# A change to a kernel

A Trainium2 kernel in raw Bass. Each change is traced through the code before it is run; then its result is given, and at the end why.

## The inputs

From the reference program:

~~~python
kernel_name = 'mk_seq_postln_d1_jaxref_r4_f4245a'
_drawn_inputs = setup_inputs
def setup_inputs(seed: int=0):
    np.random.seed(seed)
    _w = jnp.asarray
    def _L0_attn_setup():
        import jax, jax.numpy as jnp
        import numpy as np
        HIDDEN = 1024
        NUM_HEADS = 32
        HEAD_DIM = HIDDEN // NUM_HEADS
        B, S = (2, 256)
        def _alibi_slopes(n):
            start = 2.0 ** (-2.0 ** (-(np.log2(n) - 3)))
            return np.array([start ** (i + 1) for i in range(n)], dtype=np.float32)
        key = jax.random.key(seed)
        k1, k2, k3, k4 = jax.random.split(key, 4)
        hidden_states = jax.random.normal(k1, (B, S, HIDDEN), jnp.float32)
        Wq = jax.random.normal(k2, (HIDDEN, HIDDEN), jnp.float32) * 0.02
        Wkv = jax.random.normal(k3, (HIDDEN, 2 * HEAD_DIM), jnp.float32) * 0.02
        Wo = jax.random.normal(k4, (HIDDEN, HIDDEN), jnp.float32) * 0.02
        return {'hidden_states': hidden_states, 'Wq': Wq, 'Wkv': Wkv, 'Wo': Wo}
    _L0_attn_in = _L0_attn_setup()
    def _L0_ffn_setup():
        import jax, jax.numpy as jnp
        import numpy as np
        RANKS = (8, 16, 32, 64)
        TOPK = 1
        SCALING = 1.0 / 4
        key = jax.random.key(seed)
        ks = jax.random.split(key, 7)
        D_IN, D_OUT, MAX_R, N_RANKS = (1024, 1024, 64, len(RANKS))
        B_, S_ = (4, 512)
        return {'hidden_states': jax.random.normal(ks[0], (B_, S_, D_IN), jnp.float32), 'W': jax.random.normal(ks[1], (D_OUT, D_IN), jnp.float32) * 0.02, 'b': jax.random.normal(ks[2], (D_OUT,), jnp.float32) * 0.02, 'A': jax.random.normal(ks[3], (MAX_R, D_IN), jnp.float32) * 0.02, 'B': jnp.zeros((D_OUT, MAX_R), jnp.float32) + jax.random.normal(ks[4], (D_OUT, MAX_R), jnp.float32) * 0.02, 'gate_w': jax.random.normal(ks[5], (N_RANKS, D_IN), jnp.float32) * 0.02, 'gate_b': jax.random.normal(ks[6], (N_RANKS,), jnp.float32) * 0.02}
    _L0_ffn_in = _L0_ffn_setup()
    _d = {'L0_attn_hidden_states': _L0_attn_in['hidden_states'], 'L0_attn_Wq': _L0_attn_in['Wq'], 'L0_attn_Wkv': _L0_attn_in['Wkv'], 'L0_attn_Wo': _L0_attn_in['Wo'], 'L0_ffn_W': _L0_ffn_in['W'], 'L0_ffn_b': _L0_ffn_in['b'], 'L0_ffn_A': _L0_ffn_in['A'], 'L0_ffn_B': _L0_ffn_in['B'], 'L0_ffn_gate_w': _L0_ffn_in['gate_w'], 'L0_ffn_gate_b': _L0_ffn_in['gate_b']}
    _x0 = _d['L0_attn_hidden_states']
    _d['L0_attn_hidden_states'] = jax.random.normal(jax.random.fold_in(jax.random.key(seed), 1), (2, 2048, 1024), dtype=_x0.dtype)
    del _x0
    return _d
def setup_inputs(seed=0):
    import zlib
    import numpy as np
    out = dict(_drawn_inputs(seed))
    spreads = {}
    factors = {'L0_ffn_b': 3.406, 'L0_ffn_gate_b': 23.337}
    for name, (base, spread) in spreads.items():
        noise = np.random.default_rng([zlib.crc32(name.encode()), seed]).standard_normal(out[name].shape)
        drawn = base * np.exp(spread * noise) if base else spread * noise
        out[name] = jnp.asarray(drawn.astype(out[name].dtype))
    for name, factor in factors.items():
        out[name] = (out[name] * factor).astype(out[name].dtype)
    return out
~~~

## The kernel

This version passes the check below. Parts that the changes do not touch are left out, as marked.

~~~python
from contextlib import ExitStack
import numpy as np
import concourse.bass as bass
from concourse import mybir
ALU = mybir.AluOpType
ACT = mybir.ActivationFunctionType
AX = mybir.AxisListType
F32 = mybir.dt.float32
F32R = mybir.dt.float32r
BF16 = mybir.dt.bfloat16
I32 = mybir.dt.int32
P = 128
B, T, D = 2, 2048, 1024
NH, DH = 32, 32
DC = D // P
GH = P // DH
HG = NH // GH
QB = 512
NSEG = T // QB
QT = QB // P
# ... lines 21 to 26 stand in the diff
RM = max(RANKS)
WX = D + RM + NRK
WCH = WX // 3
NTT = B * T // P
DIST0 = NSEG * QT - QT
# ... lines 32 to 34 left out
def ktiles(s):
    return QT * (s + 1)
TILES_B = HG * GH * sum(ktiles(s) for s in range(NSEG))
STEPS_B = TILES_B // GH
def tiles_before(s, u):
    return HG * GH * sum(ktiles(x) for x in range(s)) + u * (GH * ktiles(s))
def steps_before(s, u):
    return HG * sum(ktiles(x) for x in range(s)) + u * ktiles(s)
# ... lines 43 to 96 left out
        def sem(name):
            return ctx.enter_context(nc.semaphore(name))
# ... lines 99 to 105 left out
def attention(nc, sb, pb, sem, slopes, xb, wq_v, wkv, att, slope_rows, ident):
    with ExitStack() as ctx:
# ... lines 108 to 143 left out
        ps_a = [pb(ctx, f"ps_a{i}", [P, QB]) for i in range(2)]
# ... lines 145 to 187 stand in the diff
        def walk(eng, prologue, unit_step, epilogue):
            with eng.Fori(0, B) as b:
                prologue(b)
                for s in range(NSEG):
                    more = s + 1 < NSEG
# ... lines 193 to 202 left out
        def ahead(s, u, d, const):
# ... lines 204 to 209 stand in the diff
            sp.dma_start(wkv_raw[:], wkv.rearrange("(c p) m -> p c m", p=P)).then_inc(wkv_in, 16)
            sp.wait_ge(vec_c, 2 * NH + 3 + QT)
            sp.dma_start(slope_rows, slope_row[:].bitcast(F32)).then_inc(rows_out, 16)
            sp.wait_ge(rows_out, 16)
# ... lines 214 to 239 stand in the diff
                load_x(b, 0)
                for u in range(2):
                    load_wq(b, 0, u)
                    stack_q(b, 0, u, u, b * TILES_B)
                put_shift(b, 0, 0, 0)
            def step(b, s, u, const, plan):
# ... lines 246 to 251 left out
                for what, arg in plan:
                    if what == "R" and arg == 4:
                        store_before(unit_no(b, s, u))
                    if what == "QE":
                        s2, u2 = ahead(s, u, 2, const)
                        stack_q(b, s2, u2, parity(s, const + 2), b * TILES_B + tiles_before(s, u))
                    if what == "C":
                        s1, u1 = ahead(s, u, 1, const)
                        put_shift(b, s1, u1, parity(s, const + 1))
# ... lines 261 to 267 stand in the diff
            nc.gpsimd.memset(identb[:], 0.0).then_inc(pool_c, 1)
            nc.gpsimd.memset(maskb[:], 0.0).then_inc(pool_c, 1)
            nc.gpsimd.memset(maskt[:], 0.0).then_inc(pool_c, 1)
            nc.gpsimd.memset(ones[:], 1.0).then_inc(pool_c, 1)
            nc.gpsimd.iota(dist_i[:], [[P, DIST0 + QT]], base=-P * DIST0, channel_multiplier=1).then_inc(pool_c, 1)
            pool.wait_ge(pool_c, 6)
            nc.gpsimd.iota(kpos_i[3 * DH:KR], [[1, T]], base=0, channel_multiplier=0).then_inc(pool_c, 1)
            pool.wait_ge(pool_c, 7)
            for m in (ident, identb):
                nc.gpsimd.affine_select(out=m[:], in_=m[:], compare_op=ALU.not_equal, fill=1.0, base=0,
                                        pattern=[[-1, P]], channel_multiplier=1).then_inc(pool_c, 1)
            nc.gpsimd.affine_select(out=maskb[:], in_=maskb[:], compare_op=ALU.is_ge, fill=MASKED, base=0,
                                    pattern=[[-1, P]], channel_multiplier=1).then_inc(pool_c, 1)
            nc.gpsimd.affine_select(out=maskt[:], in_=maskt[:], compare_op=ALU.is_ge, fill=MASKED, base=0,
# ... lines 282 to 288 stand in the diff
                    split_wq(b, 0, u)
            def step(b, s, u, const, plan):
                for what, arg in plan:
                    if what == "WS":
                        split_wq(b, *ahead(s, u, 2, const))
            walk(pool, prologue, step, lambda b: None)
        @block.scalar
# ... lines 296 to 312 stand in the diff
                    split_x(b, 0, j)
# ... lines 314 to 316 left out
            def step(b, s, u, const, plan):
                g = unit_no(b, s, u)
                for what, arg in plan:
# ... lines 320 to 325 left out
                    if what == "S":
                        k, h = arg
# ... lines 328 to 342 stand in the diff
                return alibi_c[:, bass.ds((u * GH + h) * (DIST0 + QT) + DIST0 + dist_tiles, 1)]
# ... lines 344 to 347 left out
        def _(dve):
# ... lines 349 to 369 left out
            nc.vector.tensor_tensor(wkvl[:, :, 3 * DH:P], wkv_raw[:, :, DH:2 * DH],
# ... lines 371 to 429 stand in the diff
                    split_x(b, 0, j)
# ... lines 431 to 460 left out
        def _(pe):
# ... lines 462 to 464 left out
            pe.wait_ge(vec_c, VEC_C)
# ... lines 466 to 475 stand in the diff
            def three(ps, wh, wl, mh, ml, start, stop):
                nc.tensor.matmul(ps, wh, mh, start=start, stop=False)
                nc.tensor.matmul(ps, wh, ml, start=False, stop=False)
# ... lines 479 to 492 stand in the diff
                                               ident[3 * DH:P, 3 * DH:P])
                last.then_inc(vt_ps, 1)
# ... lines 495 to 502 stand in the diff
            def scores_for_max(b, s, u, i, chunk, buf):
# ... lines 504 to 520 stand in the diff
                    turn_x(b, 0, j, b * UB)
                project_kv(b, 0)
# ... lines 523 to 536 stand in the diff
                buf = parity(s, const)
                i = 0
                for what, arg in plan:
# ... lines 540 to 543 left out
                    if what == "VT":
# ... lines 545 to 571 stand in the diff
# ... lines 572 to 574 left out
                        last.then_inc(s_full, 1)
                    if what == "PV":
# ... lines 577 to 586 stand in the diff
                                                        prob[slot][:, h, c0:], start=k == 0,
                                                        stop=k == ktiles(s) - 1)
                        last.then_inc(pv_done, 1)
            walk(pe, prologue, step, lambda b: None)
def feed_forward(nc, sb, pb, sem, xt, ot, wo_v, w_v, bias, la, lb, gate_w, gate_b, att, ident):
    with ExitStack() as ctx:
# ... lines 593 to 613 left out
        stat = [sb(ctx, f"stat{i}", [P, 2, 6], F32) for i in range(2)]
        mv = [sb(ctx, f"mv{i}", [P, 2], F32) for i in range(2)]
        var = [sb(ctx, f"var{i}", [P, 1], F32) for i in range(2)]
        root = [sb(ctx, f"root{i}", [P, 1], F32) for i in range(2)]
        inv = [sb(ctx, f"inv{i}", [P, 1], F32) for i in range(2)]
        sq = [sb(ctx, f"sq{i}", [P, 1], F32) for i in range(2)]
        half = [sb(ctx, f"half{i}", [P, 1], F32) for i in range(2)]
        rstd = [sb(ctx, f"rstd{i}", [P, 1], F32) for i in range(2)]
# ... lines 622 to 628 left out
# ... lines 629 to 634 stand in the diff
        raw_in = [sem(f"raw_in{i}") for i in range(2)]
# ... lines 636 to 664 stand in the diff
            prologue()
            with eng.Fori(0, NTT // QT - 1) as a:
                for j in range(QT):
                    step(a * QT + j, a, j, True, True)
            for j in range(QT):
# ... lines 670 to 676 stand in the diff
            return ps[:].rearrange("p a (k r) -> p (a k) r", r=P)
# ... lines 678 to 683 stand in the diff
            sp.dma_start(bias_b[:], bias.partition_broadcast(P)).then_inc(const_in, 16)
            sp.dma_start(gate_bb[:], gate_b.partition_broadcast(P)).then_inc(const_in, 16)
            for c in range(RAW):
                if c >= 2:
                    sp.wait_ge(raw_lo, c - 1)
                raw = z_sb[c % 2]
                if c < DC:
                    sp.dma_start(raw[:], wo_v[c]).then_inc(raw_in[c % 2], 16)
                elif c < 2 * DC:
                    sp.dma_start(raw[:], w_v[c - DC]).then_inc(raw_in[c % 2], 16)
                elif c == 2 * DC:
                    sp.dma_start(raw[0:RM], la).then_inc(raw_in[c % 2], 16)
                    sp.dma_start(raw[RM:RM + NRK], gate_w).then_inc(raw_in[c % 2], 16)
                else:
# ... lines 698 to 708 stand in the diff
                load_at(0, 0, 0)
                load_x(0)
                load_at(1, 0, 1)
            def step(n, a, j, has_next, has_after):
                if has_next:
# ... lines 714 to 720 stand in the diff
                sp.wait_ge(o_out[par], 16 * NTT // 2)
        @block.gpsimd
        def _(pool):
            nc.gpsimd.iota(col_i[:], [[1, RM]], base=-RANKS[0], channel_multiplier=0).then_inc(f_c, 1)
            for r in range(NRK - 1):
# ... lines 726 to 733 stand in the diff
        @block.scalar
        def _(act):
            for c in range(RAW):
                if c < DC:
                    act.wait_ge(raw_in[c % 2], 16 * (c // 2 + 1))
                    nc.scalar.activation(woh[:, c], z_sb[c % 2][:], ACT.Copy).then_inc(raw_hi, 1)
                else:
                    act.wait_ge(raw_ps, c - DC + 1)
                    src = turned(ps_t if c % 2 else ps_y)
                    if c < 2 * DC:
                        o = c - DC
                        nc.scalar.activation(wth[:, :, o * P:(o + 1) * P], src, ACT.Copy).then_inc(raw_hi, 1)
                    elif c == 2 * DC:
                        nc.scalar.activation(wth[:, :, D:WX], src[:, :, 0:RM + NRK], ACT.Copy).then_inc(raw_hi, 1)
                    else:
# ... lines 749 to 770 stand in the diff
                take_root(1, n)
            walk(act, prologue, step)
        @block.vector
        def _(dve):
# ... lines 775 to 791 left out
            dve.wait_ge(f_c, NRK)
            nc.vector.tensor_copy(col[:], col_i[:]).then_inc(f_c, 1)
# ... lines 794 to 800 stand in the diff
            def norm(i, n, src, dst, done):
# ... lines 802 to 871 stand in the diff
# ... lines 872 to 877 left out
        def _(pe):
            for c in range(DC, RAW):
# ... lines 880 to 882 left out
                for k in range(DC):
# ... lines 884 to 886 left out
                    elif c == 2 * DC:
                        last = nc.tensor.transpose(dst[:, 0:RM + NRK], raw[0:RM + NRK, k * P:(k + 1) * P],
                                                   ident[0:RM + NRK, 0:RM + NRK])
                    else:
                        last = nc.tensor.transpose(dst[0:RM], raw[:, k * RM:(k + 1) * RM], ident[:])
# ... lines 892 to 900 stand in the diff
                    for c in range(HG):
                        first, end = c == 0, c == HG - 1
                        nc.tensor.matmul(ps, ath[par][:, c], woh[:, c, cols], start=first, stop=False)
                        nc.tensor.matmul(ps, ath[par][:, c], wol[:, c, cols], start=False, stop=False)
                        last = nc.tensor.matmul(ps, atl[par][:, c], woh[:, c, cols], start=False, stop=end)
                last.then_inc(y_ps, 1)
            def second_product(n, p):
                ps = ps_z[:, p, 0:WCH]
                for c in range(DC):
# ... lines 910 to 913 left out
                    last = nc.tensor.matmul(ps, htl[:, c], wth[:, c, piece(p)], start=False, stop=False,
# ... lines 915 to 940 stand in the diff
# ... lines 941 to 944 left out
                last.then_inc(z_ps, 1)
# ... lines 946 to 948 left out
def kernel(**inputs):
# ... lines 950 to 953 left out
    for name in _INS:
        a = np.ascontiguousarray(inputs[name])
        arrays[f"in_{name}"] = a
        args.append(nc.dram_tensor(f"in_{name}", a.shape, mybir.dt.from_np(a.dtype), kind="ExternalInput").ap())
# ... lines 958 to 961 left out
~~~

## The check

Each version is built for the chip and then run in the instruction-level simulator with its race detector on. The run must end, and the outputs must be finite and agree with the reference within bounds. A version can fail by a data race, a semaphore race, a deadlock, NaN or inf, wrong values, a read of memory that it has not written, or a refusal by the build. The simulator fills memory that was never written with NaN and refuses most reads of bytes that still belong to an earlier tile.

## Change 1, to the kernel above

~~~diff
--- before.py
+++ after.py
@@ -21,6 +21,7 @@
 SCALE = DH ** -0.5
 EPS = 1e-5
 MASKED = -1.0e30
+START = 1
 KR = 3 * DH + 1
 RANKS = (8, 16, 32, 64)
 NRK = len(RANKS)
@@ -145,43 +146,47 @@
         ps_o = pb(ctx, "ps_o", [P, QB])
         ps_sum = pb(ctx, "ps_sum", [P, QB])
         ps_m = pb(ctx, "ps_m", [P, QB])
+        counters = []
+        def counter(name):
+            counters.append(sem(name))
+            return counters[-1]
         pool_c = sem("pool_c")
         vec_c = sem("vec_c")
         pe_c = sem("pe_c")
         rows_out = sem("rows_out")
         wkv_in = sem("wkv_in")
         went_on = sem("went_on")
-        x_in = sem("x_in")
-        wq_in = sem("wq_in")
-        xt_ps = sem("xt_ps")
-        xh_done = sem("xh_done")
-        xl_done = sem("xl_done")
-        kv_ps = sem("kv_ps")
-        kv_hi = sem("kv_hi")
-        kv_lo = sem("kv_lo")
-        kv_done = sem("kv_done")
-        vt_ps = sem("vt_ps")
-        vt_done = sem("vt_done")
-        wqh_done = sem("wqh_done")
-        wql_done = sem("wql_done")
-        q_ps = sem("q_ps")
-        qh_done = sem("qh_done")
-        ql_done = sem("ql_done")
-        q_in = sem("q_in")
-        c_max = sem("c_max")
-        c_vec = sem("c_vec")
-        c_ps = sem("c_ps")
-        c_out = sem("c_out")
-        c_in = sem("c_in")
-        o_copied = sem("o_copied")
-        r_done = sem("r_done")
-        at_done = sem("at_done")
-        at_out = sem("at_out")
-        s_full = sem("s_full")
-        e_done = sem("e_done")
-        a_full = sem("a_full")
-        a_done = sem("a_done")
-        pv_done = sem("pv_done")
+        x_in = counter("x_in")
+        wq_in = counter("wq_in")
+        xt_ps = counter("xt_ps")
+        xh_done = counter("xh_done")
+        xl_done = counter("xl_done")
+        kv_ps = counter("kv_ps")
+        kv_hi = counter("kv_hi")
+        kv_lo = counter("kv_lo")
+        kv_done = counter("kv_done")
+        vt_ps = counter("vt_ps")
+        vt_done = counter("vt_done")
+        wqh_done = counter("wqh_done")
+        wql_done = counter("wql_done")
+        q_ps = counter("q_ps")
+        qh_done = counter("qh_done")
+        ql_done = counter("ql_done")
+        q_in = counter("q_in")
+        c_max = counter("c_max")
+        c_vec = counter("c_vec")
+        c_ps = counter("c_ps")
+        c_out = counter("c_out")
+        c_in = counter("c_in")
+        o_copied = counter("o_copied")
+        r_done = counter("r_done")
+        at_done = counter("at_done")
+        at_out = counter("at_out")
+        s_full = counter("s_full")
+        e_done = counter("e_done")
+        a_full = counter("a_full")
+        a_done = counter("a_done")
+        pv_done = counter("pv_done")
         QDMA = 3 * GH + 1
         VEC_C = 2 * NH + 3 + QT + 8
         UB = NSEG * HG
@@ -204,6 +209,11 @@
             return (s, u + d) if const + d < HG else (s + 1, const + d - HG)
         def unit_no(b, s, u):
             return b * UB + (HG * s) + u
+        with nc.Block() as start:
+            @start.sync
+            def _(sp):
+                for c in counters:
+                    sp.sem_inc(c, START)
         block = ctx.enter_context(nc.Block())
         @block.sync
         def _(sp):
@@ -214,26 +224,26 @@
             def last_row(buf):
                 return qst[buf][3 * DH:KR].bitcast(F32)
             def load_x(b, s):
-                sp.wait_ge(xt_ps, DC * (b * NSEG + s))
+                sp.wait_ge(xt_ps, START + DC * (b * NSEG + s))
                 sp.dma_start(xs[:], xb[b, s]).then_inc(x_in, 16)
             def load_wq(b, s, u):
-                sp.wait_ge(wql_done, unit_no(b, s, u))
+                sp.wait_ge(wql_done, START + unit_no(b, s, u))
                 sp.dma_start(wq_raw[:], wq_v[u]).then_inc(wq_in, 16)
             def stack_q(b, s, u, buf, old_tiles):
                 g = unit_no(b, s, u)
-                sp.wait_ge(s_full, old_tiles)
-                sp.wait_ge(qh_done, g + 1)
-                sp.wait_ge(ql_done, g + 1)
+                sp.wait_ge(s_full, START + old_tiles)
+                sp.wait_ge(qh_done, START + g + 1)
+                sp.wait_ge(ql_done, START + g + 1)
                 sp.dma_start(last_row(buf), slope_rows[bass.ds(u * GH, GH)].rearrange("(a h) t -> a h t", a=1)).then_inc(q_in, 16)
                 for h in range(GH):
                     for row, src in ((0, qh), (1, qh), (2, ql)):
                         sp.dma_start(qst[buf][row * DH:(row + 1) * DH, h].bitcast(F32),
                                      src[h * DH:(h + 1) * DH].bitcast(F32)).then_inc(q_in, 16)
             def put_shift(b, s, u, buf):
-                sp.wait_ge(c_out, unit_no(b, s, u) + 1)
+                sp.wait_ge(c_out, START + unit_no(b, s, u) + 1)
                 sp.dma_start(last_row(buf), shift_t[:].bitcast(F32)).then_inc(c_in, 16)
             def store_before(g):
-                sp.wait_ge(at_done, g)
+                sp.wait_ge(at_done, START + g)
                 sp.dma_start(att[g - 1].rearrange("t p q -> p t q"),
                              at_sb[:].rearrange("p (t q) -> p t q", t=QT)).then_inc(at_out, 16)
             def prologue(b):
@@ -261,7 +271,7 @@
             def epilogue(b):
                 store_before(b * UB + UB)
             walk(sp, prologue, step, epilogue)
-            sp.wait_ge(at_out, 16 * B * UB)
+            sp.wait_ge(at_out, START + 16 * B * UB)
         @block.gpsimd
         def _(pool):
             nc.gpsimd.memset(ident[:], 0.0).then_inc(pool_c, 1)
@@ -282,7 +292,7 @@
                                     pattern=[[1, P]], channel_multiplier=-1).then_inc(pool_c, 1)
             def split_wq(b, s, u):
                 g = unit_no(b, s, u)
-                pool.wait_ge(wqh_done, g + 1)
+                pool.wait_ge(wqh_done, START + g + 1)
                 nc.gpsimd.tensor_tensor(wql[:], wq_raw[:], wqh[:].bitcast(F32), ALU.subtract).then_inc(wql_done, 1)
             def prologue(b):
                 for u in range(2):
@@ -296,17 +306,17 @@
         def _(act):
             def split_x(b, s, j):
                 n = DC * (b * NSEG + s) + j
-                act.wait_ge(xt_ps, n + 1)
+                act.wait_ge(xt_ps, START + n + 1)
                 nc.scalar.activation(xh[:, j], ps_m[:], ACT.Copy).then_inc(xh_done, 1)
             def split_wq(b, s, u):
                 g = unit_no(b, s, u)
-                act.wait_ge(wq_in, 16 * (g + 1))
-                act.wait_ge(q_ps, g)
+                act.wait_ge(wq_in, START + 16 * (g + 1))
+                act.wait_ge(q_ps, START + g)
                 nc.scalar.activation(wqh[:], wq_raw[:], ACT.Copy).then_inc(wqh_done, 1)
             def take_q(b, s, u):
                 g = unit_no(b, s, u)
-                act.wait_ge(q_ps, g + 1)
-                act.wait_ge(q_in, 16 * QDMA * g)
+                act.wait_ge(q_ps, START + g + 1)
+                act.wait_ge(q_in, START + 16 * QDMA * g)
                 nc.scalar.activation(qh[:], ps_m[:], ACT.Copy, scale=SCALE).then_inc(qh_done, 1)
             def prologue(b):
                 for j in range(DC):
@@ -328,15 +338,15 @@
                         c0 = max(0, k - QT * s) * P
                         slot = parity_of(steps_before(s, const) + k)
                         bank = parity_of(tiles_before(s, const) + GH * k + h)
-                        act.wait_ge(s_full, b * TILES_B + tiles_before(s, u) + GH * k + h + 1)
+                        act.wait_ge(s_full, START + b * TILES_B + tiles_before(s, u) + GH * k + h + 1)
                         if h == 0:
                             early = s == 0 and const == 0 and k < 3
-                            act.wait_ge(pv_done, b * STEPS_B + (0 if early else steps_before(s, u) + k - 2))
+                            act.wait_ge(pv_done, START + b * STEPS_B + (0 if early else steps_before(s, u) + k - 2))
                         nc.scalar.activation(prob[slot][:, h, c0:], ps_s[bank][:, c0:], ACT.Exp,
                                              bias=alibi_of(u, h, k - QT * s)).then_inc(e_done, 1)
                     if what == "OE":
-                        act.wait_ge(pv_done, b * STEPS_B + steps_before(s, u) + ktiles(s))
-                        act.wait_ge(at_done, g)
+                        act.wait_ge(pv_done, START + b * STEPS_B + steps_before(s, u) + ktiles(s))
+                        act.wait_ge(at_done, START + g)
                         nc.scalar.activation(o_sb[:], ps_o[:], ACT.Copy).then_inc(o_copied, 1)
                         nc.scalar.activation(s_sb[:], ps_sum[:], ACT.Copy).then_inc(o_copied, 1)
             def alibi_of(u, h, dist_tiles):
@@ -371,59 +381,59 @@
                                     wkvh[:, :, 3 * DH:P].bitcast(F32), ALU.subtract).then_inc(vec_c, 1)
             def split_x(b, s, j):
                 n = DC * (b * NSEG + s) + j
-                dve.wait_ge(xh_done, n + 1)
+                dve.wait_ge(xh_done, START + n + 1)
                 nc.vector.tensor_tensor(xl[:, j], ps_m[:], xh[:, j].bitcast(F32), ALU.subtract).then_inc(xl_done, 1)
             def take_kv(b, s):
                 sg = b * NSEG + s
                 cols = slice(s * QB, (s + 1) * QB)
-                dve.wait_ge(kv_ps, sg + 1)
+                dve.wait_ge(kv_ps, START + sg + 1)
                 if s == 0:
-                    dve.wait_ge(pv_done, b * STEPS_B)
+                    dve.wait_ge(pv_done, START + b * STEPS_B)
                 nc.vector.tensor_copy(kexp[0:3 * DH, cols], ps_m[0:3 * DH]).then_inc(kv_hi, 1)
                 nc.vector.tensor_copy(vt_sb[3 * DH:P], ps_m[3 * DH:P]).then_inc(kv_hi, 1)
-                dve.wait_ge(kv_hi, 2 * (sg + 1))
+                dve.wait_ge(kv_hi, START + 2 * (sg + 1))
                 nc.vector.tensor_tensor(kexp[DH:2 * DH, cols], ps_m[DH:2 * DH], kexp[DH:2 * DH, cols].bitcast(F32),
                                         ALU.subtract).then_inc(kv_lo, 1)
-                dve.wait_ge(kv_lo, sg + 1)
+                dve.wait_ge(kv_lo, START + sg + 1)
                 nc.vector.tensor_copy(kmax[0:3 * DH, cols], kexp[0:3 * DH, cols].bitcast(F32)).then_inc(kv_done, 1)
             def take_v(b, s):
                 sg = b * NSEG + s
-                dve.wait_ge(vt_ps, sg + 1)
+                dve.wait_ge(vt_ps, START + sg + 1)
                 nc.vector.tensor_copy(val[:, s * QT:(s + 1) * QT], ps_m[:, 0:QT * DH].rearrange(
                     "p (t d) -> p t d", t=QT)).then_inc(vt_done, 1)
             def take_q(b, s, u):
                 g = unit_no(b, s, u)
-                dve.wait_ge(qh_done, g + 1)
-                dve.wait_ge(q_in, 16 * QDMA * g)
+                dve.wait_ge(qh_done, START + g + 1)
+                dve.wait_ge(q_in, START + 16 * QDMA * g)
                 nc.vector.scalar_tensor_tensor(ql[:], ps_m[:], SCALE, qh[:].bitcast(F32), ALU.mult,
                                                ALU.subtract).then_inc(ql_done, 1)
             def maximum(b, s, u, i, chunk):
                 h, t, c, cols = chunk
-                dve.wait_ge(a_full, b * TILES_B + tiles_before(s, u) + i + 1)
+                dve.wait_ge(a_full, START + b * TILES_B + tiles_before(s, u) + i + 1)
                 nc.vector.tensor_reduce(mxp[:, h * QT + t, c:c + 1], ps_a[i % 2][:, 0:cols], AX.X,
                                         ALU.max).then_inc(a_done, 1)
             def shifts(b, s, u):
                 g = unit_no(b, s, u)
-                dve.wait_ge(a_done, b * TILES_B + tiles_before(s, u) + GH * ktiles(s))
+                dve.wait_ge(a_done, START + b * TILES_B + tiles_before(s, u) + GH * ktiles(s))
                 nc.vector.tensor_reduce(mx[:], mxp[:, :, 0:s + 1], AX.X, ALU.max).then_inc(c_max, 1)
-                dve.wait_ge(c_max, g + 1)
+                dve.wait_ge(c_max, START + g + 1)
                 for h in range(GH):
                     nc.vector.scalar_tensor_tensor(
                         shift[:, h * QT:(h + 1) * QT], slope_four(u, h), float(QB * s), mx[:, h * QT:(h + 1) * QT],
                         ALU.mult, ALU.subtract).then_inc(c_vec, 1)
-                dve.wait_ge(c_ps, g + 1)
-                dve.wait_ge(c_in, 16 * g)
+                dve.wait_ge(c_ps, START + g + 1)
+                dve.wait_ge(c_in, START + 16 * g)
                 nc.vector.tensor_copy(shift_t[:], ps_m[0:GH * QT, 0:P]).then_inc(c_out, 1)
             def slope_four(u, h):
                 return slope[:, bass.ds(u * GH + h, 1)].to_broadcast([P, QT])
             def divide(g, part):
                 if part < QT:
                     cols = slice(part * P, (part + 1) * P)
-                    dve.wait_ge(o_copied, 2 * g)
+                    dve.wait_ge(o_copied, START + 2 * g)
                     nc.vector.reciprocal(r_sb[:, cols], s_sb[:, cols]).then_inc(r_done, 1)
                 else:
-                    dve.wait_ge(r_done, QT * g)
-                    dve.wait_ge(at_out, 16 * (g - 1))
+                    dve.wait_ge(r_done, START + QT * g)
+                    dve.wait_ge(at_out, START + 16 * (g - 1))
                     nc.vector.tensor_tensor(at_sb[:], o_sb[:], r_sb[:], ALU.mult).then_inc(at_done, 1)
             def prologue(b):
                 for j in range(DC):
@@ -466,10 +476,10 @@
             def turn_x(b, s, j, g):
                 sg = b * NSEG + s
                 if j == 0:
-                    pe.wait_ge(x_in, 16 * (sg + 1))
-                    pe.wait_ge(c_out, g)
+                    pe.wait_ge(x_in, START + 16 * (sg + 1))
+                    pe.wait_ge(c_out, START + g)
                 else:
-                    pe.wait_ge(xl_done, DC * sg + j)
+                    pe.wait_ge(xl_done, START + DC * sg + j)
                 for t in range(QT):
                     last = nc.tensor.transpose(ps_m[:, t * P:(t + 1) * P], xs[:, t, j * P:(j + 1) * P], ident[:])
                 last.then_inc(xt_ps, 1)
@@ -479,14 +489,14 @@
                 return nc.tensor.matmul(ps, wl, mh, start=False, stop=stop)
             def project_kv(b, s):
                 sg = b * NSEG + s
-                pe.wait_ge(xh_done, DC * (sg + 1))
-                pe.wait_ge(xl_done, DC * (sg + 1))
+                pe.wait_ge(xh_done, START + DC * (sg + 1))
+                pe.wait_ge(xl_done, START + DC * (sg + 1))
                 for j in range(DC):
                     last = three(ps_m[:], wkvh[:, j], wkvl[:, j], xh[:, j], xl[:, j], j == 0, j == DC - 1)
                 last.then_inc(kv_ps, 1)
             def turn_v(b, s):
                 sg = b * NSEG + s
-                pe.wait_ge(kv_done, sg + 1)
+                pe.wait_ge(kv_done, START + sg + 1)
                 pe.sem_inc(went_on, 1)
                 for t in range(QT):
                     last = nc.tensor.transpose(ps_m[:, t * DH:(t + 1) * DH], vt_sb[3 * DH:P, t * P:(t + 1) * P],
@@ -495,8 +505,8 @@
             def project_q(b, s, u, j):
                 g = unit_no(b, s, u)
                 if j == 0:
-                    pe.wait_ge(wqh_done, g + 1)
-                    pe.wait_ge(wql_done, g + 1)
+                    pe.wait_ge(wqh_done, START + g + 1)
+                    pe.wait_ge(wql_done, START + g + 1)
                 last = three(ps_m[:], wqh[:, j], wql[:, j], xh[:, j], xl[:, j], j == 0, j == DC - 1)
                 if j == DC - 1:
                     last.then_inc(q_ps, 1)
@@ -504,17 +514,17 @@
                 h, t, c, cols = chunk
                 ps = ps_a[i % 2]
                 if i == 0:
-                    pe.wait_ge(q_in, 16 * QDMA * (unit_no(b, s, u) + 1))
-                    pe.wait_ge(kv_done, b * NSEG + s + 1)
+                    pe.wait_ge(q_in, START + 16 * QDMA * (unit_no(b, s, u) + 1))
+                    pe.wait_ge(kv_done, START + b * NSEG + s + 1)
                 early = isinstance(u, int) and s == 0 and u == 0 and i < 2
-                pe.wait_ge(a_done, b * TILES_B + (0 if early else tiles_before(s, u) + i - 1))
+                pe.wait_ge(a_done, START + b * TILES_B + (0 if early else tiles_before(s, u) + i - 1))
                 last = nc.tensor.matmul(ps[:, 0:cols], qst[buf][0:KR, h, t * P:(t + 1) * P],
                                         kmax[0:KR, c * QB:c * QB + cols], start=True, stop=c < s)
                 if c == s:
                     last = nc.tensor.matmul(ps[:, cols - P:cols], identb[:], maskb[:], start=False, stop=True)
                 last.then_inc(a_full, 1)
             def turn_shift(b, s, u):
-                pe.wait_ge(c_vec, GH * (unit_no(b, s, u) + 1))
+                pe.wait_ge(c_vec, START + GH * (unit_no(b, s, u) + 1))
                 nc.tensor.transpose(ps_m[0:GH * QT, 0:P], shift[:], ident[:]).then_inc(c_ps, 1)
             def prologue(b):
                 for j in range(DC):
@@ -523,14 +533,14 @@
                 turn_v(b, 0)
                 for u in range(2):
                     if u == 0:
-                        pe.wait_ge(vt_done, b * NSEG + 1)
+                        pe.wait_ge(vt_done, START + b * NSEG + 1)
                     else:
-                        pe.wait_ge(ql_done, b * UB + 1)
+                        pe.wait_ge(ql_done, START + b * UB + 1)
                     for j in range(DC):
                         project_q(b, 0, u, j)
                 for i, chunk in enumerate(a_chunks(0)):
                     scores_for_max(b, 0, 0, i, chunk, 0)
-                pe.wait_ge(ql_done, b * UB + 2)
+                pe.wait_ge(ql_done, START + b * UB + 2)
                 turn_shift(b, 0, 0)
             def step(b, s, u, const, plan):
                 g = unit_no(b, s, u)
@@ -545,27 +555,27 @@
                         turn_v(b, s + 1)
                     if what == "Q":
                         if arg == 0 and ("VT", 0) in plan:
-                            pe.wait_ge(vt_done, b * NSEG + s + 2)
+                            pe.wait_ge(vt_done, START + b * NSEG + s + 2)
                         elif arg == 0:
-                            pe.wait_ge(c_out, g + 1)
+                            pe.wait_ge(c_out, START + g + 1)
                         project_q(b, *ahead(s, u, 2, const), arg)
                     if what == "A":
                         scores_for_max(b, *ahead(s, u, 1, const), i, arg, parity(s, const + 1))
                         i += 1
                     if what == "C":
                         if ("QE", 0) in plan:
-                            pe.wait_ge(ql_done, g + 3)
+                            pe.wait_ge(ql_done, START + g + 3)
                         else:
-                            pe.wait_ge(c_out, g + 1)
+                            pe.wait_ge(c_out, START + g + 1)
                         turn_shift(b, *ahead(s, u, 1, const))
                     if what == "S":
                         k, h = arg
                         c0 = max(0, k - QT * s) * P
                         bank = parity_of(tiles_before(s, const) + GH * k + h)
                         if arg == (0, 0):
-                            pe.wait_ge(c_in, 16 * (g + 1))
+                            pe.wait_ge(c_in, START + 16 * (g + 1))
                         early = s == 0 and const == 0 and GH * k + h < 3
-                        pe.wait_ge(e_done, b * TILES_B + (0 if early else tiles_before(s, u) + GH * k + h - 2))
+                        pe.wait_ge(e_done, START + b * TILES_B + (0 if early else tiles_before(s, u) + GH * k + h - 2))
                         diagonal = k >= QT * s
                         last = nc.tensor.matmul(ps_s[bank][:, c0:], kexp[0:KR, k * P:(k + 1) * P],
                                                 qst[buf][0:KR, h, c0:], start=True, stop=not diagonal)
@@ -577,10 +587,10 @@
                         k = arg
                         c0 = max(0, k - QT * s) * P
                         slot = parity_of(steps_before(s, const) + k)
-                        pe.wait_ge(e_done, b * TILES_B + tiles_before(s, u) + GH * (k + 1))
+                        pe.wait_ge(e_done, START + b * TILES_B + tiles_before(s, u) + GH * (k + 1))
                         if k == 0:
-                            pe.wait_ge(vt_done, b * NSEG + s + 1)
-                            pe.wait_ge(o_copied, 2 * g)
+                            pe.wait_ge(vt_done, START + b * NSEG + s + 1)
+                            pe.wait_ge(o_copied, START + 2 * g)
                         for ps, weights in ((ps_o, val[:, k]), (ps_sum, ones[:])):
                             for h in range(GH):
                                 last = nc.tensor.matmul(ps[h * DH:(h + 1) * DH, c0:], weights,
@@ -629,6 +639,10 @@
         ps_t = pb(ctx, "ps_t", [P, 2, 512])
         ps_z = pb(ctx, "ps_z", [P, 3, 512])
         ps_l = pb(ctx, "ps_l", [P, 512])
+        counters = []
+        def counter(name):
+            counters.append(sem(name))
+            return counters[-1]
         went_on = sem("went_on_2")
         const_in = sem("const_in")
         f_c = sem("f_c")
@@ -636,29 +650,29 @@
         raw_hi = sem("raw_hi")
         raw_lo = sem("raw_lo")
         raw_ps = sem("raw_ps")
-        at_in = sem("at_in")
-        ath_done = sem("ath_done")
-        atl_done = sem("atl_done")
-        x2_in = sem("x2_in")
-        y_ps = sem("y_ps")
-        y_done = sem("y_done")
-        ln = [{n: sem(f"ln{i}_{n}") for n in ("stat", "mean", "var", "root", "inv", "sq", "half", "rstd")}
+        at_in = counter("at_in")
+        ath_done = counter("ath_done")
+        atl_done = counter("atl_done")
+        x2_in = counter("x2_in")
+        y_ps = counter("y_ps")
+        y_done = counter("y_done")
+        ln = [{n: counter(f"ln{i}_{n}") for n in ("stat", "mean", "var", "root", "inv", "sq", "half", "rstd")}
               for i in range(2)]
-        h_done = sem("h_done")
-        hb_done = sem("hb_done")
-        t_ps = sem("t_ps")
-        hth_done = sem("hth_done")
-        htl_done = sem("htl_done")
-        g_ps = sem("g_ps")
-        g_vec = sem("g_vec")
-        t_done = sem("t_done")
-        l_ps = sem("l_ps")
-        tth_done = sem("tth_done")
-        ttl_done = sem("ttl_done")
-        z_ps = sem("z_ps")
-        z_done = sem("z_done")
-        o_done = sem("o_done")
-        o_out = [sem(f"o_out{i}") for i in range(2)]
+        h_done = counter("h_done")
+        hb_done = counter("hb_done")
+        t_ps = counter("t_ps")
+        hth_done = counter("hth_done")
+        htl_done = counter("htl_done")
+        g_ps = counter("g_ps")
+        g_vec = counter("g_vec")
+        t_done = counter("t_done")
+        l_ps = counter("l_ps")
+        tth_done = counter("tth_done")
+        ttl_done = counter("ttl_done")
+        z_ps = counter("z_ps")
+        z_done = counter("z_done")
+        o_done = counter("o_done")
+        o_out = [counter(f"o_out{i}") for i in range(2)]
         NZ = 3
         RAW = 2 * DC + 2
         def walk(eng, prologue, step):
@@ -670,7 +684,7 @@
                 step(NTT - QT + j, NTT // QT - 1, j, j + 1 < QT, j + 2 < QT)
         def if_used_wait(eng, n, par):
             if not (isinstance(n, int) and n < 2):
-                eng.wait_ge(y_ps, n - 1)
+                eng.wait_ge(y_ps, START + n - 1)
         def tile_after(a, j, d):
             return a + (j + d) // QT, (j + d) % QT
         def turned(ps):
@@ -678,6 +692,11 @@
         def piece(p):
             return slice(p * WCH, (p + 1) * WCH)
         last_piece = D - (NZ - 1) * WCH
+        with nc.Block() as start:
+            @start.sync
+            def _(sp):
+                for c in counters:
+                    sp.sem_inc(c, START)
         block = ctx.enter_context(nc.Block())
         @block.sync
         def _(sp):
@@ -698,11 +717,11 @@
                     sp.dma_start(raw[:, 0:DC * RM].rearrange("p (o r) -> p o r", o=DC),
                                  lb.rearrange("(o p) r -> p o r", p=P)).then_inc(raw_in[c % 2], 16)
             def load_at(n, a, t):
-                sp.wait_ge(ath_done, n)
-                sp.wait_ge(atl_done, n)
+                sp.wait_ge(ath_done, START + n)
+                sp.wait_ge(atl_done, START + n)
                 sp.dma_start(at_raw[:], att_tiles[a, t]).then_inc(at_in, 16)
             def load_x(n):
-                sp.wait_ge(y_done, n)
+                sp.wait_ge(y_done, START + n)
                 sp.dma_start(x_sb[:], xt[n]).then_inc(x2_in, 16)
             att_tiles = att.rearrange("(a g) t p q -> a t p g q", g=HG)
             def prologue():
@@ -714,7 +733,7 @@
                     load_x(n + 1)
                 if has_after:
                     load_at(n + 2, *tile_after(a, j, 2))
-                sp.wait_ge(o_done, n + 1)
+                sp.wait_ge(o_done, START + n + 1)
                 sp.dma_start(ot[n], z_sb[j % 2][:]).then_inc(o_out[j % 2], 16)
             walk(sp, prologue, step)
             for par in range(2):
@@ -726,8 +745,8 @@
                 nc.gpsimd.memset(rank_step[:, r:r + 1], float(RANKS[r + 1] - RANKS[r])).then_inc(f_c, 1)
             pool.wait_ge(const_in, 32)
             def add_bias(n):
-                pool.wait_ge(h_done, n + 1)
-                pool.wait_ge(z_done, 2 * n)
+                pool.wait_ge(h_done, START + n + 1)
+                pool.wait_ge(z_done, START + 2 * n)
                 nc.gpsimd.tensor_tensor(hb_sb[:], h_sb[:], bias_b[:], ALU.add).then_inc(hb_done, 1)
             walk(pool, lambda: add_bias(0),
                  lambda n, a, j, has_next, has_after: add_bias(n + 1) if has_next else None)
@@ -749,22 +768,22 @@
                         nc.scalar.activation(bth[:].rearrange("r (o p) -> r o p", p=P), src[0:RM],
                                              ACT.Copy).then_inc(raw_hi, 1)
             def split_at(n, par):
-                act.wait_ge(at_in, 16 * (n + 1))
+                act.wait_ge(at_in, START + 16 * (n + 1))
                 if_used_wait(act, n, par)
                 nc.scalar.activation(ath[par][:], at_raw[:], ACT.Copy).then_inc(ath_done, 1)
             def take_root(i, n):
-                act.wait_ge(ln[i]["var"], n + 1)
+                act.wait_ge(ln[i]["var"], START + n + 1)
                 nc.scalar.activation(root[i][:], var[i][:], ACT.Sqrt).then_inc(ln[i]["root"], 1)
             def prologue():
                 split_at(0, 0)
                 split_at(1, 1)
                 take_root(0, 0)
             def step(n, a, j, has_next, has_after):
-                act.wait_ge(t_ps, n + 1)
+                act.wait_ge(t_ps, START + n + 1)
                 nc.scalar.activation(hth[:], turned(ps_t), ACT.Copy).then_inc(hth_done, 1)
                 if has_next:
                     take_root(0, n + 1)
-                act.wait_ge(l_ps, n + 1)
+                act.wait_ge(l_ps, START + n + 1)
                 nc.scalar.activation(tth[:], ps_l[0:RM, 0:P], ACT.Copy).then_inc(tth_done, 1)
                 if has_after:
                     split_at(n + 2, j % 2)
@@ -794,7 +813,7 @@
             dve.wait_ge(f_c, NRK + 1)
             dve.wait_ge(const_in, 32)
             def split_at(n, par):
-                dve.wait_ge(ath_done, n + 1)
+                dve.wait_ge(ath_done, START + n + 1)
                 if_used_wait(dve, n, par)
                 nc.vector.tensor_tensor(atl[par][:], at_raw[:], ath[par][:].bitcast(F32),
                                         ALU.subtract).then_inc(atl_done, 1)
@@ -802,70 +821,70 @@
                 s = ln[i]
                 for k in range(2):
                     nc.vector.bn_stats(stat[i][:, k], src[:, k * 512:(k + 1) * 512]).then_inc(s["stat"], 1)
-                dve.wait_ge(s["stat"], 2 * (n + 1))
+                dve.wait_ge(s["stat"], START + 2 * (n + 1))
                 dve.sem_inc(went_on, 1)
                 nc.vector.bn_aggr(mv[i][:], stat[i][:].rearrange("p a k -> p (a k)")).then_inc(s["mean"], 1)
-                dve.wait_ge(s["mean"], n + 1)
+                dve.wait_ge(s["mean"], START + n + 1)
                 nc.vector.tensor_scalar(var[i][:], mv[i][:, 1:2], EPS, None, ALU.add).then_inc(s["var"], 1)
-                dve.wait_ge(s["root"], n + 1)
+                dve.wait_ge(s["root"], START + n + 1)
                 nc.vector.reciprocal(inv[i][:], root[i][:]).then_inc(s["inv"], 1)
-                dve.wait_ge(s["inv"], n + 1)
+                dve.wait_ge(s["inv"], START + n + 1)
                 nc.vector.tensor_tensor(sq[i][:], inv[i][:], inv[i][:], ALU.mult).then_inc(s["sq"], 1)
-                dve.wait_ge(s["sq"], n + 1)
+                dve.wait_ge(s["sq"], START + n + 1)
                 nc.vector.scalar_tensor_tensor(half[i][:], sq[i][:], -0.5, var[i][:], ALU.mult,
                                                ALU.mult).then_inc(s["half"], 1)
-                dve.wait_ge(s["half"], n + 1)
+                dve.wait_ge(s["half"], START + n + 1)
                 nc.vector.scalar_tensor_tensor(rstd[i][:], half[i][:], 1.5, inv[i][:], ALU.add,
                                                ALU.mult).then_inc(s["rstd"], 1)
-                dve.wait_ge(s["rstd"], n + 1)
+                dve.wait_ge(s["rstd"], START + n + 1)
                 nc.vector.tensor_scalar(dst, src, mv[i][:, 0:1], rstd[i][:, 0:1], ALU.subtract,
                                         ALU.mult).then_inc(done, 1)
             def first_norm(n):
-                dve.wait_ge(y_ps, n + 1)
-                dve.wait_ge(x2_in, 16 * (n + 1))
+                dve.wait_ge(y_ps, START + n + 1)
+                dve.wait_ge(x2_in, START + 16 * (n + 1))
                 nc.vector.tensor_tensor(y_sb[:], ps_y[:].rearrange("p a n -> p (a n)"), x_sb[:],
                                         ALU.add).then_inc(y_done, 1)
-                dve.wait_ge(y_done, n + 1)
-                dve.wait_ge(t_ps, n)
-                dve.wait_ge(hb_done, n)
+                dve.wait_ge(y_done, START + n + 1)
+                dve.wait_ge(t_ps, START + n)
+                dve.wait_ge(hb_done, START + n)
                 norm(0, n, y_sb[:], h_sb[:], h_done)
             def choose(n):
-                dve.wait_ge(g_ps, n + 1)
+                dve.wait_ge(g_ps, START + n + 1)
                 g = ps_z[:, NZ - 1, last_piece + RM:WCH]
                 nc.vector.tensor_tensor(gate[:], g, gate_bb[:], ALU.add).then_inc(g_vec, 1)
                 for r in range(1, NRK):
-                    dve.wait_ge(g_vec, (NRK + 1) * n + r)
+                    dve.wait_ge(g_vec, START + (NRK + 1) * n + r)
                     nc.vector.tensor_tensor(gate[:, r:r + 1], gate[:, r - 1:r], gate[:, r:r + 1],
                                             ALU.max).then_inc(g_vec, 1)
-                dve.wait_ge(g_vec, (NRK + 1) * n + NRK)
+                dve.wait_ge(g_vec, START + (NRK + 1) * n + NRK)
                 nc.vector.scalar_tensor_tensor(taken[:], gate[:, 0:NRK - 1], gate[:, NRK - 1:NRK], rank_step[:],
                                                ALU.is_lt, ALU.mult, accum_out=width[:]).then_inc(g_vec, 1)
-                dve.wait_ge(g_vec, (NRK + 1) * (n + 1))
+                dve.wait_ge(g_vec, START + (NRK + 1) * (n + 1))
                 nc.vector.scalar_tensor_tensor(t_sb[:], col[:], width[:, 0:1],
                                                ps_z[:, NZ - 1, last_piece:last_piece + RM],
                                                ALU.is_lt, ALU.mult).then_inc(t_done, 1)
-                dve.wait_ge(tth_done, n + 1)
+                dve.wait_ge(tth_done, START + n + 1)
                 nc.vector.tensor_tensor(ttl[:], ps_l[0:RM, 0:P], tth[:].bitcast(F32),
                                         ALU.subtract).then_inc(ttl_done, 1)
             def second_norm(n, j, stored):
                 z = z_sb[j % 2]
-                dve.wait_ge(z_ps, n + 1)
-                dve.wait_ge(hb_done, n + 1)
-                dve.wait_ge(o_out[j % 2], 16 * stored)
+                dve.wait_ge(z_ps, START + n + 1)
+                dve.wait_ge(hb_done, START + n + 1)
+                dve.wait_ge(o_out[j % 2], START + 16 * stored)
                 cut = (NZ - 1) * WCH
                 nc.vector.tensor_tensor(z[:, 0:cut].rearrange("p (a n) -> p a n", n=WCH), ps_z[:, 0:NZ - 1, 0:WCH],
                                         hb_sb[:, 0:cut].rearrange("p (a n) -> p a n", n=WCH),
                                         ALU.add).then_inc(z_done, 1)
                 nc.vector.tensor_tensor(z[:, cut:D], ps_z[:, NZ - 1, 0:last_piece], hb_sb[:, cut:D],
                                         ALU.add).then_inc(z_done, 1)
-                dve.wait_ge(z_done, 2 * (n + 1))
+                dve.wait_ge(z_done, START + 2 * (n + 1))
                 norm(1, n, z[:], z[:], o_done)
             def prologue():
                 split_at(0, 0)
                 split_at(1, 1)
                 first_norm(0)
             def step(n, a, j, has_next, has_after):
-                dve.wait_ge(hth_done, n + 1)
+                dve.wait_ge(hth_done, START + n + 1)
                 nc.vector.tensor_tensor(htl[:], turned(ps_t), hth[:].bitcast(F32), ALU.subtract).then_inc(htl_done, 1)
                 if has_next:
                     first_norm(n + 1)
@@ -892,9 +911,9 @@
                 last.then_inc(raw_ps, 1)
             pe.wait_ge(raw_lo, RAW)
             def first_product(n, par):
-                pe.wait_ge(ath_done, n + 1)
-                pe.wait_ge(atl_done, n + 1)
-                pe.wait_ge(y_done, n)
+                pe.wait_ge(ath_done, START + n + 1)
+                pe.wait_ge(atl_done, START + n + 1)
+                pe.wait_ge(y_done, START + n)
                 for half_no in range(2):
                     cols = slice(half_no * 512, (half_no + 1) * 512)
                     ps = ps_y[:, half_no]
@@ -915,26 +934,26 @@
                                             skip_group_check=True)
                 return last
             def step(n, a, j, has_next, has_after):
-                pe.wait_ge(h_done, n + 1)
-                pe.wait_ge(htl_done, n)
+                pe.wait_ge(h_done, START + n + 1)
+                pe.wait_ge(htl_done, START + n)
                 for k in range(DC):
                     last = nc.tensor.transpose(ps_t[:, k // QT, (k % QT) * P:(k % QT + 1) * P],
                                                h_sb[:, k * P:(k + 1) * P], ident[:])
                 last.then_inc(t_ps, 1)
                 if has_next:
                     first_product(n + 1, (j + 1) % 2)
-                pe.wait_ge(hth_done, n + 1)
-                pe.wait_ge(htl_done, n + 1)
-                pe.wait_ge(z_done, 2 * n)
+                pe.wait_ge(hth_done, START + n + 1)
+                pe.wait_ge(htl_done, START + n + 1)
+                pe.wait_ge(z_done, START + 2 * n)
                 second_product(n, NZ - 1).then_inc(g_ps, 1)
                 second_product(n, 0)
-                pe.wait_ge(t_done, n + 1)
-                pe.wait_ge(ttl_done, n)
+                pe.wait_ge(t_done, START + n + 1)
+                pe.wait_ge(ttl_done, START + n)
                 pe.sem_inc(went_on, 1)
                 nc.tensor.transpose(ps_l[0:RM, 0:P], t_sb[:], ident[:]).then_inc(l_ps, 1)
                 second_product(n, 1)
-                pe.wait_ge(tth_done, n + 1)
-                pe.wait_ge(ttl_done, n + 1)
+                pe.wait_ge(tth_done, START + n + 1)
+                pe.wait_ge(ttl_done, START + n + 1)
                 for p in range(NZ):
                     cols = slice(p * WCH, min(D, (p + 1) * WCH))
                     ps = ps_z[:, p, 0:cols.stop - cols.start]
~~~

### Trace

1. The hunks in order.
   - Constants: `START = 1`.
   - Attention semaphores: those from `x_in` to `pv_done` are made by `counter(...)`. `pool_c`, `vec_c`, `pe_c`, `rows_out`, `wkv_in` and `went_on` keep `sem`.
   - A new block `start`: sync runs `sp.sem_inc(c, START)` for each counter before the main block.
   - Waits of sync, gpsimd, scalar, vector and tensor in attention gain `START +`.
   - Feed-forward: `at_in` through `o_out` become counters, the eight `ln` semaphores of each norm among them. `const_in`, `f_c`, `raw_*` and `went_on_2` do not. There is a second `start` block, and waits gain `START +`.
   - No buffer, bank, shape or operand changes.

2. The list of counters: does every counter receive its increment exactly once? `counters.append(sem(name))` followed by `return counters[-1]` records each one. The dictionary comprehension for `ln` calls `counter` 16 times. `o_out` calls it twice. The loop in `start` is a Python loop outside any `Fori`, so each value becomes 1 once. `counters` is a fresh local list in each function, so the feed-forward loop does not touch the attention semaphores again. The semaphores are entered by the outer `sem` helper, and no number of theirs is reused within the feed-forward part by the printed code.

3. Order of the offset against the first engine increment and the first wait. PE's first turn waits `x_in >= 1 + 16`, ACT waits `xt_ps >= 1 + 1`, and sync waits `xt_ps >= 1`. The `start` block closes before `block = ctx.enter_context(nc.Block())`. The order rests on the end of a block joining the engines. The two-part kernel needs the same join when SBUF and PSUM of attention are handed to the feed-forward part. With it, every offset is in place before any engine waits, and a first value of 1 is fixed.

4. Two sources on one semaphore: does that leave a wait ambiguous? `xt_ps` goes 0 to 1 by sync and then 2, 3, ... by PE. Wait 2 can be met only by PE's first increment, because the 1 precedes it. The printed `f_c` is likewise raised by gpsimd and later by vector behind `dve.wait_ge(f_c, NRK)`, so ordered increments by two engines are met elsewhere. This closes through the block order of step 3.

5. Attention waits, first trips. `load_x(0,0)` needs `xt_ps >= 1`, met by the offset. `take_q` at g = 0 needs `q_ps >= 2` and `q_in >= 1`. `stack_q` at g = 0 needs `s_full >= 1`, `qh_done >= 2` and `ql_done >= 2`. `QDMA` is 13, so after the first stack `q_in` is 1 + 208 = 209, and `scores_for_max` waits `START + 208` = 209. `shifts` at g = 0 waits `c_in >= 1`. No trip needs more than its producer can give, since both sides move by the same 1.

6. A middle trip: b = 0, s = 1, u = 3, k = 5, h = 2. `TILES_B` = 8 * 4 * 40 = 1280. `tiles_before(1, 3)` = 32 * 4 + 3 * 32 = 224. ACT waits `s_full >= 1 + 224 + 20 + 2 + 1` = 248. The matching score is increment number 247, and it brings the value to 248. PE's buffer wait is `e_done >= 1 + 244`, which is 244 exponentials, as before the shift. The distance of two banks is kept.

7. Last trips in attention: g reaches 64. `store_before(64)` waits `at_done >= 65`, the offset and 64 products. The closing `at_out` wait is 1 + 1024 = 1025, the whole of 64 stores. `divide` waits `at_out >= 1 + 16 * (g - 1)`, so for g = 1 it is 1 and for g = 64 it is 1009. `at_sb` is free when it is rewritten.

8. Waits left alone in attention: `pool_c >= 6`, `pool_c >= 7`, `vec_c >= 2 * NH + 3 + QT`, `vec_c >= VEC_C` and `rows_out >= 16`. None is a counter, so each must stay. Lines such as 320 to 325, 431 to 460 and 540 to 543 are left out; whether any wait sits there cannot be settled from them.

9. Feed-forward, n = 0. `ath_done >= 1` lets `load_at(0)` go, and ACT waits `at_in >= 17`. For n = 1 `load_at` waits `ath_done >= 2` and `atl_done >= 2`. Norm at n = 0 waits `stat >= 3` after two statistics, then `mean >= 2`, `var >= 2`, `root >= 2` and so on. `choose(0)` has `g_vec` 1, 2, 3, 4, 5, 6 and waits 2, 3, 4, 5, 6, matching five instructions. At n = 31 `g_vec` ends at 161 and the last wait is 1 + 5 * 32 = 161. `if_used_wait` at n = 2 waits `y_ps >= 2`, one product, as before.

10. The unshifted waits here: `const_in`, `f_c`, `raw_in`, `raw_ps` and `raw_lo` are not counters. One printed line is a counter wait without the offset: `sp.wait_ge(o_out[par], 16 * NTT // 2)`. `NTT` is 32, so it asks for 256, while the semaphore runs 1, 17, ..., 241, 257. Can it pass before the last store of that parity? After 15 stores the value is 241, which is below 256. It needs at least 15 of the 16 completions of the last store. On the chip the Trainium skill's DMA page says the completions arrive per engine, so 256 can be seen with one share still landing. If a transfer raises its semaphore by 16 in one step at its end, only 257 meets it. No later kernel access to `ot` or `z_sb` is printed.

11. Could an earlier store's share mix in? `second_norm` waits `o_out[j % 2] >= START + 16 * stored` before rewriting `z`, and stores of one parity follow it through `o_done`. Two stores on one `o_out` are therefore not in flight together, and the 256 wait has only the last store left to meet it.

12. A DMA semaphore that starts at 1: the Trainium skill's DMA rules ask for 0 at first DMA use and waits at multiples of 16. `x_in`, `wq_in`, `q_in`, `c_in`, `at_out`, `at_in`, `x2_in` and `o_out` break that wording. Arithmetically each full wait still demands all 16s: 17 needs the whole first transfer, since the offset supplies only the 1. Whether a check enforces the wording is not shown, so it stays a residual risk for refusal or a semaphore report.

13. Weighing. All printed steady waits keep their old distance, so no deadlock arises from them, and no threshold exceeds 1 plus the former total. The riskiest access is the final store, guarded by the unshifted `sp.wait_ge(o_out[par], 16 * NTT // 2)`. It is closed by 241 < 256 when a completion counts as 16 at once. If shares count singly, a semaphore race would be the first failure. The forecast leans to a pass.

Verdict before the run: it passes the check (chance of passing: 66 in 100).

### Result

The version failed with a semaphore race.

~~~text
SemaphoreRace: SP (I-63738) waits for semaphore $181 o_out0 >= 256, which can be met part-way through SP (I-63734) (incremented it to 257): on hardware the wait may pass before all of it has landed.
~~~

## Trying a fix

Step 10 found it: the unshifted `sp.wait_ge(o_out[par], 16 * NTT // 2)` asks for 256 while the last store, I-63738's counterpart I-63734 in the message, takes `o_out0` from 241 to 257. The repair must ask for 257 by adding `START`; the line serves both parities.

~~~diff
--- before.py
+++ after.py
@@ -738,5 +738,5 @@
             walk(sp, prologue, step)
             for par in range(2):
-                sp.wait_ge(o_out[par], 16 * NTT // 2)
+                sp.wait_ge(o_out[par], START + 16 * NTT // 2)
         @block.gpsimd
         def _(pool):
~~~

`START + 16 * NTT // 2` is 1 + 256 = 257, the value after the offset and all 16 stores of a parity, so only full completion meets it and no deadlock arises. Every other printed counter wait already carries the offset. What remains is a wait on a counter in a left-out line, or a second report on the two-source counters, which the first run would probably have shown earlier. Chance of passing: 88 in 100.

The patched version passed the check.

The patched version passed, which confirms that asking for the full count clears the report and that no other wait trips the check; it was not run on a chip. The patch cures the fault at its own line, for both parities, and gives up nothing of the change: the offsets and both `start` blocks stay. No other printed wait on a counter lacks `START`.

## Why change 1 failed

The rule that decides the case is in the message and in the Trainium skill's DMA page: the engines of one transfer finish independently, and only the full count means that all data landed. Before the change `o_out` started at 0, so 256 was the full count of 16 stores.

On a chip the unshifted wait can pass with one share of the last output tile of its parity unlanded. No printed access follows it, and whether the program's end waits for that share is not shown; not run.

The trace in hindsight. Step 10 found the line and the right numbers, then left open whether a completion counts as 16 at once: "If a transfer raises its semaphore by 16 in one step at its end, only 257 meets it." The DMA page it cited had settled that, since the 16 arrive as separate increments. Step 13 then called the access "closed by 241 < 256 when a completion counts as 16 at once" and leaned to a pass, although step 10 had the condition for the race.

Step 10's remark that no later access is printed does not matter to a check on the wait itself. Step 11 is right that only the last store can meet 256, but that is the race, not a defence.

Step 12's worry about a semaphore starting at 1 was not what failed: the patched version keeps those starts and passes. Step 3 rests on a join at a block's end; the pass agrees with it in the simulator only.

To carry over. When a semaphore that DMAs raise by 16 is given a starting offset, check every wait on it, the closing one included, against offset plus a whole number of 16s; a threshold between two such values can be met part-way through a transfer.
